# Start-up reordering: index and span loads first, node features loaded in five column blocks, and source-row products interleaved with the edge-count matmuls

A Trainium2 kernel in raw Bass, reviewed for correctness before it was run.

## The reference

~~~python
import numpy as np
import jax
import jax.numpy as jnp
def _softmax(x, axis=-1):
    return jax.nn.softmax(x, axis=axis)
def _gelu(x):
    return jax.nn.gelu(x, approximate=True)
def _silu(x):
    return jax.nn.silu(x)
def _sigmoid(x):
    return jax.nn.sigmoid(x)
def _layernorm(x, axis=-1, eps=1e-05):
    m = jnp.mean(x, axis=axis, keepdims=True)
    v = jnp.var(x, axis=axis, keepdims=True)
    return (x - m) / jnp.sqrt(v + eps)
def _scatter_add(tgt, idx, src, axis=0):
    return tgt.at[idx].add(src)
def _segment_sum(src, seg, n):
    return jax.ops.segment_sum(src, seg, n)
kernel_name = 'mk_gnn_resnorm_d2_gnn_r16_7bb477'
def setup_inputs(seed: int=0):
    np.random.seed(seed)
    _w = jnp.asarray
    def _rec_inputs():
        import jax
        import jax.numpy as jnp
        _gk = jax.random.key(seed)
        x = -8.776e-05 + 1 * jax.random.normal(jax.random.fold_in(_gk, 1), (625, 512), jnp.float32)
        src = jax.random.randint(jax.random.fold_in(_gk, 2), (10000,), 0, 625, jnp.int32)
        dst = jax.random.randint(jax.random.fold_in(_gk, 3), (10000,), 0, 625, jnp.int32)
        _o = jnp.argsort(dst, stable=True)
        src = src[_o]
        dst = dst[_o]
        edge_attr_128 = 0.000283511 + 1.00007 * jax.random.normal(jax.random.fold_in(_gk, 11), (10000, 128), jnp.float32)
        edge_type_2 = jax.random.randint(jax.random.fold_in(_gk, 13), (10000,), 0, 2, jnp.int32)
        return (x, src, dst, edge_attr_128, edge_type_2)
    x, src, dst, edge_attr_128, edge_type_2 = _rec_inputs()
    def _L0_gnn_setup():
        import jax, jax.numpy as jnp
        import numpy as np
        N, E = (625, 9375)
        HD, ED = (512, 128)
        BN_EPS = 1e-05
        key = jax.random.key(seed)
        ks = jax.random.split(key, 16)
        s = 0.02
        return {'h': jax.random.normal(ks[0], (N, HD), jnp.float32), 'edge_index': jax.random.randint(ks[1], (2, E), 0, N, jnp.int32), 'edge_attr': jax.random.normal(ks[2], (E, ED), jnp.float32), 'W1': jax.random.normal(ks[3], (HD, HD + ED), jnp.float32) * s, 'b1': jnp.zeros((HD,), jnp.float32), 'W2': jax.random.normal(ks[4], (HD, HD), jnp.float32) * s, 'b2': jnp.zeros((HD,), jnp.float32), 'W_ih': jax.random.normal(ks[5], (3 * HD, HD), jnp.float32) * s, 'W_hh': jax.random.normal(ks[6], (3 * HD, HD), jnp.float32) * s, 'b_ih': jnp.zeros((3 * HD,), jnp.float32), 'b_hh': jnp.zeros((3 * HD,), jnp.float32), 'gamma': jnp.ones((HD,), jnp.float32), 'beta': jnp.zeros((HD,), jnp.float32), 'run_mean': jnp.zeros((HD,), jnp.float32), 'run_var': jnp.ones((HD,), jnp.float32)}
    _L0_gnn_all = _L0_gnn_setup()
    _L0_gnn_in = {k: v for k, v in _L0_gnn_all.items() if k in ('W1', 'b1', 'W2', 'b2', 'W_ih', 'W_hh', 'b_ih', 'b_hh', 'gamma', 'beta', 'run_mean', 'run_var')}
    del _L0_gnn_all
    def _L1_gnn_setup():
        import jax, jax.numpy as jnp
        import numpy as np
        NUM_RELATIONS = 2
        NUM_BASES = 30
        HIDDEN = 512
        N_NODES = 625
        N_EDGES = 10000
        def rgcn_gate_layer(x, row, col, edge_type, basis, att, gate_w, root, bias):
            H = x.shape[1]
            w = jnp.einsum('rb,bio->rio', att, basis)
            x_j = x[col]
            msgs = []
            for r in range(NUM_RELATIONS):
                gate = jax.nn.sigmoid(x_j @ gate_w[r, :, 0])
                msgs.append(gate[:, None] * x_j @ w[r])
            msg = jnp.where((edge_type == 0)[:, None], msgs[0], msgs[1])
            agg = jax.ops.segment_sum(msg, row, num_segments=x.shape[0])
            return agg + x @ root + bias
        key = jax.random.key(seed)
        ks = jax.random.split(key, 16)
        H, R, B = (HIDDEN, NUM_RELATIONS, NUM_BASES)
        bound = 1.0 / np.sqrt(B * H)
        u = lambda k, shape: jax.random.uniform(k, shape, jnp.float32, -bound, bound)
        inp = {'x': jax.random.normal(ks[0], (N_NODES, H), jnp.float32), 'edge_index': jax.random.randint(ks[1], (2, N_EDGES), 0, N_NODES, jnp.int32), 'edge_type': jax.random.randint(ks[2], (N_EDGES,), 0, R, jnp.int32), 'basis1': u(ks[3], (B, H, H)), 'att1': u(ks[4], (R, B)), 'gate_w1': u(ks[5], (R, H, 1)), 'root1': u(ks[6], (H, H)), 'bias1': u(ks[7], (H,)), 'basis2': u(ks[8], (B, H, H)), 'att2': u(ks[9], (R, B)), 'gate_w2': u(ks[10], (R, H, 1)), 'root2': u(ks[11], (H, H)), 'bias2': u(ks[12], (H,))}
        return inp
    _L1_gnn_all = _L1_gnn_setup()
    _L1_gnn_in = {k: v for k, v in _L1_gnn_all.items() if k in ('basis1', 'att1', 'gate_w1', 'root1', 'bias1', 'basis2', 'att2', 'gate_w2', 'root2', 'bias2')}
    del _L1_gnn_all
    return {'x': x, 'src': src, 'dst': dst, 'edge_attr_128': edge_attr_128, 'edge_type_2': edge_type_2, 'L0_gnn_W1': _L0_gnn_in['W1'], 'L0_gnn_b1': _L0_gnn_in['b1'], 'L0_gnn_W2': _L0_gnn_in['W2'], 'L0_gnn_b2': _L0_gnn_in['b2'], 'L0_gnn_W_ih': _L0_gnn_in['W_ih'], 'L0_gnn_W_hh': _L0_gnn_in['W_hh'], 'L0_gnn_b_ih': _L0_gnn_in['b_ih'], 'L0_gnn_b_hh': _L0_gnn_in['b_hh'], 'L0_gnn_gamma': _L0_gnn_in['gamma'], 'L0_gnn_beta': _L0_gnn_in['beta'], 'L0_gnn_run_mean': _L0_gnn_in['run_mean'], 'L0_gnn_run_var': _L0_gnn_in['run_var'], 'L1_gnn_basis1': _L1_gnn_in['basis1'], 'L1_gnn_att1': _L1_gnn_in['att1'], 'L1_gnn_gate_w1': _L1_gnn_in['gate_w1'], 'L1_gnn_root1': _L1_gnn_in['root1'], 'L1_gnn_bias1': _L1_gnn_in['bias1'], 'L1_gnn_basis2': _L1_gnn_in['basis2'], 'L1_gnn_att2': _L1_gnn_in['att2'], 'L1_gnn_gate_w2': _L1_gnn_in['gate_w2'], 'L1_gnn_root2': _L1_gnn_in['root2'], 'L1_gnn_bias2': _L1_gnn_in['bias2']}
def reference(x, src, dst, edge_attr_128, edge_type_2, L0_gnn_W1, L0_gnn_b1, L0_gnn_W2, L0_gnn_b2, L0_gnn_W_ih, L0_gnn_W_hh, L0_gnn_b_ih, L0_gnn_b_hh, L0_gnn_gamma, L0_gnn_beta, L0_gnn_run_mean, L0_gnn_run_var, L1_gnn_basis1, L1_gnn_att1, L1_gnn_gate_w1, L1_gnn_root1, L1_gnn_bias1, L1_gnn_basis2, L1_gnn_att2, L1_gnn_gate_w2, L1_gnn_root2, L1_gnn_bias2):
    import jax
    import jax.numpy as jnp
    def _L0_gnn_ref(h, edge_index, edge_attr, W1, b1, W2, b2, W_ih, W_hh, b_ih, b_hh, gamma, beta, run_mean, run_var):
        import jax, jax.numpy as jnp
        import numpy as np
        N, E = (625, 9375)
        HD, ED = (512, 128)
        BN_EPS = 1e-05
        src, dst = (edge_index[0], edge_index[1])
        m_in = jnp.concatenate([h[src], edge_attr], axis=1)
        m = jax.nn.relu(m_in @ W1.T + b1) @ W2.T + b2
        agg = jax.ops.segment_sum(m, dst, num_segments=h.shape[0])
        gi = agg @ W_ih.T + b_ih
        gh = h @ W_hh.T + b_hh
        i_r, i_z, i_n = jnp.split(gi, 3, axis=1)
        h_r, h_z, h_n = jnp.split(gh, 3, axis=1)
        r = jax.nn.sigmoid(i_r + h_r)
        z = jax.nn.sigmoid(i_z + h_z)
        n = jnp.tanh(i_n + r * h_n)
        h_new = (1.0 - z) * n + z * h
        bn = gamma * (h_new - run_mean) * jax.lax.rsqrt(run_var + BN_EPS) + beta
        return h + bn
    def _L1_gnn_ref(x, edge_index, edge_type, basis1, att1, gate_w1, root1, bias1, basis2, att2, gate_w2, root2, bias2):
        import jax, jax.numpy as jnp
        import numpy as np
        NUM_RELATIONS = 2
        NUM_BASES = 30
        HIDDEN = 512
        N_NODES = 625
        N_EDGES = 10000
        def rgcn_gate_layer(x, row, col, edge_type, basis, att, gate_w, root, bias):
            H = x.shape[1]
            w = jnp.einsum('rb,bio->rio', att, basis)
            x_j = x[col]
            msgs = []
            for r in range(NUM_RELATIONS):
                gate = jax.nn.sigmoid(x_j @ gate_w[r, :, 0])
                msgs.append(gate[:, None] * x_j @ w[r])
            msg = jnp.where((edge_type == 0)[:, None], msgs[0], msgs[1])
            agg = jax.ops.segment_sum(msg, row, num_segments=x.shape[0])
            return agg + x @ root + bias
        row, col = (edge_index[0], edge_index[1])
        h = jax.nn.relu(rgcn_gate_layer(x, row, col, edge_type, basis1, att1, gate_w1, root1, bias1))
        out = rgcn_gate_layer(h, row, col, edge_type, basis2, att2, gate_w2, root2, bias2)
        return out
    edge_index = jnp.stack([src, dst])
    x = _layernorm(x + _L0_gnn_ref(x, edge_index, edge_attr_128, L0_gnn_W1, L0_gnn_b1, L0_gnn_W2, L0_gnn_b2, L0_gnn_W_ih, L0_gnn_W_hh, L0_gnn_b_ih, L0_gnn_b_hh, L0_gnn_gamma, L0_gnn_beta, L0_gnn_run_mean, L0_gnn_run_var), axis=-1)
    x = _layernorm(x + _L1_gnn_ref(x, edge_index, edge_type_2, L1_gnn_basis1, L1_gnn_att1, L1_gnn_gate_w1, L1_gnn_root1, L1_gnn_bias1, L1_gnn_basis2, L1_gnn_att2, L1_gnn_gate_w2, L1_gnn_root2, L1_gnn_bias2), axis=-1)
    return x
_drawn_inputs = setup_inputs
def setup_inputs(seed=0):
    import zlib
    import numpy as np
    out = dict(_drawn_inputs(seed))
    spreads = {'L0_gnn_b1': (0.0, 0.1),
     'L0_gnn_b2': (0.0, 0.1),
     'L0_gnn_b_ih': (0.0, 0.436),
     'L0_gnn_b_hh': (0.0, 0.635),
     'L0_gnn_gamma': (1.0, 0.2),
     'L0_gnn_beta': (0.0, 0.1),
     'L0_gnn_run_mean': (0.0, 0.1),
     'L0_gnn_run_var': (1.0, 0.6)}
    factors = {'L1_gnn_basis1': 8.0,
     'L1_gnn_att1': 8.0,
     'L1_gnn_gate_w1': 8.0,
     'L1_gnn_root1': 8.0,
     'L1_gnn_bias1': 8.0,
     'L1_gnn_basis2': 8.0,
     'L1_gnn_att2': 8.0,
     'L1_gnn_gate_w2': 8.0,
     'L1_gnn_root2': 7.264,
     'L1_gnn_bias2': 8.0}
    for name, (base, spread) in spreads.items():
        noise = np.random.default_rng([zlib.crc32(name.encode()), seed]).standard_normal(out[name].shape)
        drawn = base * np.exp(spread * noise) if base else spread * noise
        out[name] = jnp.asarray(drawn.astype(out[name].dtype))
    for name, factor in factors.items():
        out[name] = (out[name] * factor).astype(out[name].dtype)
    return out
~~~

## The kernel before

This version passed the check below.

Parts that the change does not touch are left out, as marked.

~~~python
from contextlib import ExitStack
import numpy as np
import concourse.bass as bass
from concourse import mybir
from concourse.alu_op_type import AluOpType as ALU
ACT = mybir.ActivationFunctionType
AX = mybir.AxisListType
F32 = mybir.dt.float32
F32R = mybir.dt.float32r
F16 = mybir.dt.float16
BF16 = mybir.dt.bfloat16
I32 = mybir.dt.int32
P = 128
N = 625
NT = 5
NP = NT * P
E = 10000
ET = 80
H = 512
KT = H // P
ED = 128
BASES = 30
REL = 2
UNIT = 4
UNITS = ET // UNIT
TURN = 4
TURNS = UNITS // TURN
EA_BANKS = (5, 7, 6, 6)
QTR = 4
BK = BASES * QTR
CONSTS = 8
WT = H // (QTR * 16)
HALF = NP // 2
RN = REL * NP
EXACT = 4096
GPACK = 32
PACK = 8
BN_EPS = 1e-5
LN_EPS = 1e-5
SLOTS = 2
def plan_jobs():
# ... lines 42 to 46 left out
    def source(layer, n):
        return [(("xT", layer, n), "A"), (("gate", layer, n), "A")]
    for n in range(NT):
        jobs += [(("r", n), "A"), composed.pop(0), (("z", n), "A")]
# ... lines 51 to 81 left out
def gnn_kernel(nc, t):
    jobs = Jobs()
    ctx = ExitStack()
    with ctx:
        def sb(name, shape, dt=F32):
            return ctx.enter_context(nc.sbuf_tensor(name, shape, dt))
        def sem(name):
            return ctx.enter_context(nc.semaphore(name))
        x_sb = sb("x_sb", [P, NT, H])
        xT = sb("xT", [P, KT, NP])
        x1 = sb("x1", [P, NT, H])
        with nc.sbuf_tensor("CT", [P, NT, RN], F32) as CT:
# ... lines 94 to 96 left out
        R = sb("R", [P, NT * H])
        RT = sb("RT", [P, KT, NP])
# ... lines 99 to 101 left out
        with nc.sbuf_tensor("X", [P, 14 * 1024], F32) as X:
            pass
        with (nc.sbuf_tensor("x_kept", [P, 4608], F32),
              nc.sbuf_tensor("rhi", [P, 2, UNIT, H], F32R) as rhi,
              nc.sbuf_tensor("rlo", [P, 2, UNIT, H], F32R) as rlo,
              nc.sbuf_tensor("oh", [P, 2, UNIT, P], F32R) as oh):
# ... lines 108 to 115 left out
        iota = sb("iota", [P, RN], F16)
        ident = sb("ident", [P, P])
        esrc = sb("esrc", [P, ET], I32)
        edst = sb("edst", [P, ET], I32)
        etyp = sb("etyp", [P, ET], I32)
        dstf = sb("dstf", [P, ET])
        keyf = sb("keyf", [P, ET])
        srcf = sb("srcf", [P, ET])
        drow = sb("drow", [ET, P], I32)
        span = sb("span", [ET, 2])
        tab = work[0:1, 0:3 * NT * ET].rearrange("p (q j t) -> p q j t", q=3, j=NT)
        has = work[0:1, 1200:1600].rearrange("p (j t) -> p j t", j=NT)
        has2 = work[0:1, 1600:2000].rearrange("p (j t) -> p j t", j=NT)
        sprow = sb("sprow", [1, 2, ET])
        uspan = sb("uspan", [1, 3, UNITS])
        winf = sb("winf", [1, UNITS + 1])
# ... lines 132 to 136 left out
        gspan = sb("gspan", [1, 3, NT], I32)
        rows = ev[0:1].rearrange("p s n -> p (s n)")
        gbias = W2T[0:2].rearrange("p k n -> p (k n)")[:, 0:3 * H]
        rbias = bn[0:1]
# ... lines 141 to 154 left out
        ps = ctx.enter_context(nc.psum_tensor("ps", [P, 8, 512], F32))
        flat = ps[:].rearrange("p b n -> p (b n)")
        eaT = X[:, 0:1024].rearrange("p (s n) -> p s n", s=2)
        gat = X[:, 1024:3072].rearrange("p (s n) -> p s n", s=UNIT)
        pre = x1[:, 0:UNIT]
        W1bT = X[:, 4096:4608]
        W1aT = X[:, 4608:6656].rearrange("p (k n) -> p k n", k=KT)
        u_sb = X[:, 6656:9216].rearrange("p (k n) -> p k n", k=NT)
        ohs = X[:, 9216:11776].bitcast(BF16).rearrange("p (s n) -> p s n", s=UNIT)
        ohd = X[:, 11776:12032].bitcast(BF16).rearrange("p (s n) -> p s n", s=UNIT)
        drowf = X[0:ET, 14032:14160]
        WihT = X[:, 0:6144].rearrange("p (k n) -> p k n", k=KT)
        WhhT = X[:, 6144:12288].rearrange("p (k n) -> p k n", k=KT)
# ... lines 168 to 170 left out
        h1 = x_sb
        root = [xT[:, :, 0:H], W2T[:, :, :]]
        idx_in = sem("idx_in")
        span_in = sem("span_in")
        const_in = sem("const_in")
        u_in = sem("u_in")
        x_in = sem("x_in")
        w1b_in = sem("w1b_in")
        rows_in = sem("rows_in")
        w2_in = sem("w2_in")
        gbias_in = sem("gbias_in")
# ... lines 182 to 194 left out
        sel_ready = sem("sel_ready")
        span_ready = sem("span_ready")
        span_row = sem("span_row")
        spans_in_sbuf = sem("spans_in_sbuf")
        hot_ready = sem("hot_ready")
# ... lines 200 to 202 left out
        u_acc = sem("u_acc")
        u_drained = sem("u_drained")
        ea_done = sem("ea_done")
        pre_ready = sem("pre_ready")
        hi_ready = sem("hi_ready")
        lo_ready = sem("lo_ready")
        oh_ready = sem("oh_ready")
        oh_free = sem("oh_free")
        sums_done = sem("sums_done")
        r_acc = sem("r_acc")
        var_ready = sem("var_ready")
        std_ready = sem("std_ready")
        r_drained = sem("r_drained")
        bank_full = sem("bank_full")
        drained = {"A": sem("act_drained"), "V": sem("dve_drained")}
        basis_used = sem("basis_used")
        n_ready = sem("n_ready")
        x1_sum = sem("x1_sum")
        sd_ready = sem("sd_ready")
        x1_ready = sem("x1_ready")
        cnt_ready = sem("cnt_ready")
        m_hi_ready = sem("m_hi_ready")
        flag_ready = sem("flag_ready")
        ct_rounded = sem("ct_rounded")
        out_ready = sem("out_ready")
        def drained_by(eng, name):
            e, n = jobs.drains[name]
            eng.wait_ge(drained[e], n)
        def full(eng, name):
            eng.wait_ge(bank_full, jobs.at[name] + 1)
        def windows(eng, tile):
            v = eng.value_load(wins[0:1, bass.ds(tile, 1)], min_val=0, max_val=PACK * PACK * (NT + 1) * UNITS)
            first = (v % PACK).with_bounds(min_val=0, max_val=NT - 1)
            end = (v // PACK % PACK).with_bounds(min_val=1, max_val=NT)
            return [first, end, v // (PACK * PACK)]
        def unit_span(eng, j):
            v = eng.value_load(gspan[0:1, 2, j:j + 1], min_val=0, max_val=GPACK * GPACK * (NT + 2) * UNITS)
            first = (v % GPACK).with_bounds(min_val=0, max_val=UNITS - 1)
            end = (v // GPACK % GPACK).with_bounds(min_val=1, max_val=UNITS)
            return [first, end, v // (GPACK * GPACK)]
        block = ctx.enter_context(nc.Block())
        @block.sync
        def _(sp):
            sp.dma_start(xT[:], t["xT"]).then_inc(u_in, 16)
            sp.dma_start(W1aT, t["W1aT"]).then_inc(u_in, 16)
            sp.dma_start(rows, t["rows"]).then_inc(rows_in, 16)
            for a, b in ((drow[:], t["dstrow"]), (tab, t["tab"]), (ident[:], t["ident"])):
                sp.dma_start(a, b).then_inc(span_in, 16)
            for a, b in ((esrc, t["src"]), (edst, t["dst"]), (etyp, t["typ"]), (iota, t["iota"])):
                sp.dma_start(a[:], b).then_inc(idx_in, 16)
            for a, b in ((pick, t["pick"]), (maskc, t["maskc"]), (att, t["att"]), (gw, t["gw"])):
                sp.dma_start(a[:], b).then_inc(const_in, 16)
            for i, a in enumerate(t["bn"]):
                sp.dma_start(bn_rows[:, i], a.broadcast_to([P, H])).then_inc(const_in, 16)
            sp.dma_start(W1bT, t["W1bT"]).then_inc(w1b_in, 16)
            sp.dma_start(x_sb[:], t["x"]).then_inc(x_in, 16)
            sp.dma_start(W2T[:], t["W2T"]).then_inc(w2_in, 16)
            def load_basis(c):
                layer, tile, half = c // (2 * WT), c // 2 % WT, c % 2
                if c >= SLOTS:
                    old = c - SLOTS
                    if old % 2:
                        full(sp, ("w", old // (2 * WT), old // 2 % WT))
                    else:
                        sp.wait_ge(basis_used, old // 2 + 1)
                src = t["basis"][layer].rearrange(
                    "b (c w g h s) o -> (b c) w g h (s o)", c=QTR, w=WT, g=4, h=2)[:, tile, :, half]
                sp.dma_start(basis[:, c % SLOTS].rearrange("p g s o -> p g (s o)"),
                             src).then_inc(basis_in[c % SLOTS], 16)
            for c in range(SLOTS):
                load_basis(c)
            for n in range(NT):
                sp.wait_ge(u_drained, n + 1)
                sp.dma_start(t["u"][n * P:(n + 1) * P, :], u_sb[:, n]).then_inc(u_out, 16)
            with sp.Fori(0, UNITS // 2) as it:
                for s in range(2):
                    sp.wait_ge(ea_done, it * (2 * UNIT) + UNIT * (s + 1))
                    sp.dma_start(eaT[:, s], t["eaT"][:, bass.ds(it * (2 * UNIT * P) + s * H, H)]
                                 ).then_inc(ea_in[s], 16)
            sp.wait_ge(r_drained, NT)
            sp.dma_start(WihT, t["WihT"]).then_inc(gru_in, 16)
            sp.dma_start(WhhT, t["WhhT"]).then_inc(gru_in, 16)
            nb = SLOTS
            for name, _ in jobs.list:
                if name[0] == "w":
                    _, layer, tile = name
                    for _ in range(2):
                        if nb < 2 * WT * 2:
                            load_basis(nb)
                            nb += 1
                    drained_by(sp, name)
                    sp.dma_start(t["w"][layer][tile], ev[:, tile % 2]).then_inc(w_out[tile % 2], 16)
                    if tile == WT - 1:
                        for s in range(2):
                            sp.wait_ge(w_out[s], 16 * (layer + 1) * WT // 2)
                        if layer == 1:
                            sp.wait_ge(x1_ready, NT)
                        for r in range(REL):
                            for k in range(KT):
                                src = t["w"][layer].rearrange(
                                    "w (g r c s) o -> r c (w g) s o", g=4, r=REL, c=QTR)[r, k]
                                sp.dma_start(w_sb[layer][:, r, k], src).then_inc(w_in[layer], 16)
                if name == ("agg", KT - 1, 1):
                    full(sp, name)
                    sp.dma_start(gbias, t["gbias"]).then_inc(gbias_in, 16)
                if name == ("in", NT - 1):
                    full(sp, name)
                    sp.dma_start(root[0], t["root"][0]).then_inc(root_in[0], 16)
                    sp.dma_start(root[1], t["root"][1]).then_inc(root_in[1], 16)
                    sp.wait_ge(x1_ready, NT)
                    sp.dma_start(rbias, t["rbias"]).then_inc(rbias_in, 16)
            for n in range(NT):
                sp.wait_ge(out_ready, n + 1)
                sp.dma_start(t["out"][n * P:(n + 1) * P, :], h1[:, n]).then_inc(y_out, 16)
            sp.wait_ge(y_out, 16 * NT)
            sp.wait_ge(u_out, 16 * NT)
        @block.gpsimd
        def _(pool):
            pool.wait_ge(idx_in, 64)
            pool.wait_ge(u_out, 16 * NT)
            for e in range(ET):
                pool.wait_ge(pre_ready, e + 1)
                nc.gpsimd.indirect_dma_start(
                    gat[:, e % 4], None, t["u"][:, :],
                    bass.IndirectOffsetOnAxis(ap=esrc[:, e:e + 1], axis=0)).then_inc(gat_in[e % 4], 16)
        @block.scalar
        def _(act):
            for n in range(NT):
                act.wait_ge(u_acc, n + 1)
                nc.scalar.copy(u_sb[:, n], ps[:, 5 + n % 3]).then_inc(u_drained, 1)
            for j in range(NT):
                act.wait_ge(ct_acc, j + 1)
                b = 3 * (j % 2) * 512
                nc.scalar.copy(CT[:, j], flat[:, b:b + RN]).then_inc(ct_drained, 1)
            act.wait_ge(var_ready, 1)
            nc.scalar.activation(bn[:, 0], bn[:, 1], ACT.Sqrt).then_inc(std_ready, 1)
            with act.Fori(0, UNITS // 2) as it:
                for h in range(2):
                    act.wait_ge(sums_done, it * 2 + h + 1)
                    for s in range(UNIT):
                        act.wait_ge(pre_ready, it * (2 * UNIT) + h * UNIT + s + 5)
                        nc.scalar.activation(rhi[:, h, s], pre[:, s], ACT.Relu).then_inc(hi_ready, 1)
            for n in range(NT):
                act.wait_ge(r_acc, 1)
                nc.scalar.copy(R_v[:, n], ps[:, n]).then_inc(r_drained, 1)
            nw = 0
            for name, e in jobs.list:
                kind = name[0]
                bank = ps[:, jobs.bank(name)]
                if kind == "w":
                    if nw >= 2:
                        act.wait_ge(w_out[nw % 2], 16 * (nw // 2))
                if e == "A":
                    full(act, name)
                    if kind == "RT":
                        ins = nc.scalar.copy(RT[:, :, name[1] * P:(name[1] + 1) * P],
                                             bank.rearrange("p (k n) -> p k n", k=KT))
                    elif kind == "agg":
                        ins = nc.scalar.copy(aggT[:, name[1], 0:HALF], bank[:, 0:HALF])
                    elif kind in "rz":
                        if name[1] >= 1:
                            act.wait_ge(x1_sum, name[1])
                        ins = nc.scalar.activation(gru[:, "rz".index(kind)], bank, ACT.Sigmoid)
                    elif kind == "w":
                        ins = nc.scalar.copy(ev[:, nw % 2], bank)
                        nw += 1
                    elif kind == "xT":
                        ins = nc.scalar.copy(RT[:, :, name[2] * P:(name[2] + 1) * P],
                                             bank.rearrange("p (k n) -> p k n", k=KT))
                    elif kind == "gate":
                        ins = nc.scalar.activation(gate[:, name[1], 2 * name[2]:2 * name[2] + 2],
                                                   bank[:, 0:REL], ACT.Sigmoid)
                    elif kind == "out":
                        ins = nc.scalar.activation(h1[:, name[2]], bank, ACT.Relu)
                    ins.then_inc(drained["A"], 1)
                if name == ("agg", KT - 1, 1):
                    act.wait_ge(flag_ready, 1)
                    many = act.value_load(flag[0:1, 0:1], min_val=0, max_val=1)
                    with act.If(many < 1):
                        for n in range(NT):
                            nc.scalar.copy(CT_r[:, n], CT[:, n]).then_inc(ct_rounded, 1)
                    with act.If(many > 0):
                        act.nop().then_inc(ct_rounded, NT)
# ... lines 386 to 406 left out
        def _(dve):
# ... lines 408 to 421 left out
            step(dve.tensor_copy(drowf, drow[:]))
            dve.tensor_reduce(span[:, 0:1], drowf, AX.X, ALU.min)
            dve.tensor_reduce(span[:, 1:2], drowf, AX.X, ALU.max).then_inc(span_ready, 1)
            dve.wait_ge(idx_in, 64)
            dve.tensor_copy(srcf[:], esrc[:])
# ... lines 427 to 429 left out
            step(dve.tensor_tensor(keyf[:], keyf[:], srcf[:], ALU.add))
            dve.wait_ge(span_row, 1)
            step(dve.tensor_copy(sprow[:, 0:2], ps[0:1, 4, 0:2 * ET].rearrange("p (q t) -> p q t", q=2)))
            by_unit = sprow[:, 0:2].rearrange("p q (u s) -> p q u s", s=UNIT)
            dve.tensor_reduce(uspan[:, 0], by_unit[:, 0], AX.X, ALU.min)
# ... lines 435 to 443 left out
            dve.tensor_tensor(wins[:], winp[:, 2], uspan[:, 0], ALU.add)
            rows_of = [sprow[:, q:q + 1, :].broadcast_to([1, NT, ET]) for q in range(2)]
            dve.tensor_tensor(has, rows_of[0], tab[:, 0], ALU.is_le)
            step(dve.tensor_tensor(has2, rows_of[1], tab[:, 0], ALU.is_ge))
# ... lines 448 to 451 left out
            step(dve.tensor_reduce(gspf[:, 1], has, AX.X, ALU.max))
            step(dve.tensor_scalar(gspf[:, 0], gspf[:, 0], -1.0, float(ET), ALU.mult, ALU.add))
            step(dve.tensor_scalar(gspf[:, 0], gspf[:, 0], float(ET - 1), None, ALU.min))
            step(nc.vector.scalar_tensor_tensor(out=gspf[:, 1], in0=gspf[:, 0], scalar=1.0,
                                                in1=gspf[:, 1], op0=ALU.add, op1=ALU.max))
# ... lines 457 to 495 left out
            def add_rows(it, h, tiles):
                for s in tiles:
# ... lines 498 to 500 left out
                    dve.wait_ge(lo_ready, e + 1)
                    dve.tensor_tensor(pre[:, s], ps[:, EA_BANKS[s]], gat[:, s], ALU.add
                                      ).then_inc(pre_ready, 1)
            def split(it, h, tiles):
# ... lines 505 to 537 left out
            with dve.Fori(0, TURNS - 1) as it:
                turn(it)
            turn(TURNS - 1, last=True)
            dve.wait_ge(ct_drained, NT)
            for n in range(NT):
                last = dve.tensor_reduce(cnt[:, n:n + 1], CT[:, n], AX.X, ALU.add)
            last.then_inc(cnt_ready, 1)
            def layer_norm(rows_in, rows_out, turn, done):
                dve_bn = dve.bn_stats(stat[:, 0], rows_in)
                step(dve_bn)
                dve.bn_aggr(mv[:, 0], stat[:, 0]).then_inc(x1_sum, 1)
                dve.wait_ge(sd_ready, turn + 1)
                step(dve.reciprocal(sd[:, 0, 1:2], sd[:, 0, 0:1]))
                dve.tensor_scalar(rows_out, rows_in, mv[:, 0, 0:1], sd[:, 0, 1:2], ALU.subtract,
                                  ALU.mult).then_inc(done, 1)
            for name, e in jobs.list:
                kind = name[0]
                bank = ps[:, jobs.bank(name)]
                if e == "V":
                    full(dve, name)
# ... lines 558 to 567 left out
                        ins = dve.tensor_tensor(gru[:, 2], bank, gru[:, 0], ALU.mult)
                    elif kind == "in":
                        drained_by(dve, ("hn", name[1]))
                        ins = dve.tensor_tensor(gru[:, 2], bank, gru[:, 2], ALU.add)
                    elif kind == "M":
                        _, layer, m, r = name
                        dve.wait_ge(m_hi_ready, layer * NT * REL + m * REL + r + 1)
                        ins = nc.vector.scalar_tensor_tensor(
                            out=Mlo[:, m, r], in0=bank, scalar=gate[:, layer, 2 * m + r:2 * m + r + 1],
                            in1=Mhi[:, m, r].bitcast(F32), op0=ALU.mult, op1=ALU.subtract)
                    elif kind == "out":
                        ins = dve.tensor_tensor(h1[:, name[2]], bank, x1[:, name[2]], ALU.add)
                    ins.then_inc(drained["V"], 1)
                if kind == "in":
                    n = name[1]
                    drained_by(dve, name)
                    dve.wait_ge(n_ready, n + 1)
                    drained_by(dve, ("z", n))
                    dve.wait_ge(x_in, 16)
                    step(dve.tensor_tensor(gru[:, 2], x_sb[:, n], gru[:, 3], ALU.subtract))
                    step(dve.tensor_tensor(gru[:, 2], gru[:, 1], gru[:, 2], ALU.mult))
                    step(dve.tensor_tensor(gru[:, 3], gru[:, 2], gru[:, 3], ALU.add))
                    step(dve.tensor_tensor(gru[:, 2], gru[:, 3], bn[:, 0], ALU.mult))
                    step(dve.tensor_tensor(gru[:, 2], gru[:, 2], bn[:, 1], ALU.add))
                    step(nc.vector.scalar_tensor_tensor(out=gru[:, 3], in0=x_sb[:, n], scalar=2.0,
                                                        in1=gru[:, 2], op0=ALU.mult, op1=ALU.add))
                    layer_norm(gru[:, 3], x1[:, n], n, x1_ready)
                if name == ("cnt", 1):
                    drained_by(dve, name)
                    step(dve.tensor_reduce(flagf[:], cntrow[0:1, 0:NP], AX.X, ALU.max))
                    dve.tensor_scalar(flag[:], flagf[:], float(EXACT), None, ALU.is_gt).then_inc(flag_ready, 1)
                if kind == "out" and name[1] == 1:
                    drained_by(dve, name)
                    layer_norm(h1[:, name[2]], h1[:, name[2]], NT + name[2], out_ready)
        @block.tensor
        def _(pe):
            pe.nop().then_inc(hot_free, UNIT + UNITS * UNIT)
            pe.nop().then_inc(oh_free, UNIT + NT * UNIT)
            pe.wait_ge(u_in, 32)
            pe.wait_ge(rows_in, 16)
            pe.wait_ge(setup_ready, 1)
            for n in range(NT):
                if n >= 3:
                    pe.wait_ge(u_drained, n - 2)
                bank = ps[:, 5 + n % 3]
                pe.matmul(bank, ones[0:1, :], rows[0:1, 0:H], start=True, stop=False)
                for k in range(KT):
                    mm = pe.matmul(bank, xT[:, k, n * P:(n + 1) * P], W1aT[:, k], start=False,
                                   stop=(k == KT - 1))
                mm.then_inc(u_acc, 1)
                if n == 0:
                    pe.wait_ge(span_ready, 1)
                    for q in range(2):
                        mm = pe.matmul(ps[0:1, 4, q * ET:(q + 1) * ET], span[:, q:q + 1], ident[0:ET, 0:ET],
                                       start=True, stop=True)
                    mm.then_inc(span_row, 1)
            pe.wait_ge(spans_in_sbuf, 1)
            ahead = unit_span(pe, 0)
            for j in range(NT):
                if j == 1:
                    pe.wait_ge(u_drained, NT)
                if j >= 2:
                    pe.wait_ge(ct_drained, j - 1)
                banks = [ps[:, 3 * (j % 2) + c, 0:min(512, RN - 512 * c)] for c in range(3)]
                for bank in banks:
                    pe.matmul(bank, zer[:, 0:P], zer[:, 0:bank.shape[1]], start=True, stop=True)
                (first, end, before), ahead = ahead, unit_span(pe, (j + 1) % NT)
                with pe.Fori(first, end) as g:
                    for s in range(UNIT):
                        pe.wait_ge(hot_ready, (g + before) * UNIT + s + 1)
                        for c, bank in enumerate(banks):
                            mm = pe.matmul(bank, ohd[:, s], ohs[:, s, 512 * c:512 * c + bank.shape[1]],
                                           start=False, stop=True, skip_group_check=True)
                        mm.then_inc(hot_free, 1)
                pe.matmul(banks[2], zer[:, 0:P], zer[:, 0:banks[2].shape[1]], start=False, stop=True,
                          skip_group_check=True).then_inc(ct_acc, 1)
            pe.wait_ge(ct_drained, NT)
            pe.wait_ge(u_drained, NT)
            pe.wait_ge(w1b_in, 16)
            for n in range(NT):
                pe.matmul(ps[:, n], zer[:, 0:P], zer, start=True, stop=True)
            pe.nop().then_inc(ea_done, 2 * UNIT)
            pe.nop().then_inc(sums_done, 2)
            def attributes(it, h, s):
                if s == 0:
                    pe.wait_ge(ea_in[h % 2], (it * (TURN // 2) + h // 2 + 1) * 16)
                pe.wait_ge(pre_ready, it * (TURN * UNIT) + h * UNIT + s + (1, 1, 2, 4)[s])
                pe.matmul(ps[:, EA_BANKS[s]], eaT[:, h % 2, s * P:(s + 1) * P], W1bT,
                          start=True, stop=True).then_inc(ea_done, 1)
            def sums(it, h, span):
                first, end, before = span
                with pe.Fori(first, end) as j:
                    into = ps[:, bass.ds(j, 1)].rearrange("p b n -> p (b n)")
                    pe.wait_ge(lo_ready, it * (TURN * UNIT) + (h + 2) * UNIT)
                    for s in range(UNIT):
                        pe.wait_ge(oh_ready, (j + before) * UNIT + s + 1)
                        pe.matmul(into, oh[:, h % 2, s], rhi[:, h % 2, s], start=False, stop=True, skip_group_check=True)
                        pe.matmul(into, oh[:, h % 2, s], rlo[:, h % 2, s], start=False, stop=True, skip_group_check=True
                                  ).then_inc(oh_free, 1)
                pe.matmul(ps[:, 0, 0:64], zer[:, 0:P], zer[:, 0:64], start=False, stop=True,
                          skip_group_check=True).then_inc(sums_done, 1)
            def unit(it, h):
                attributes(it, h + 1, 0)
                attributes(it, h + 1, 1)
                span = windows(pe, it * TURN + h)
                attributes(it, h + 1, 2)
                sums(it, h, span)
                attributes(it, h + 1, 3)
            for s in range(UNIT):
                attributes(0, 0, s)
            with pe.Fori(0, TURNS - 1) as it:
                for h in range(TURN):
                    unit(it, h)
            for h in range(TURN - 1):
                unit(TURNS - 1, h)
            sums(TURNS - 1, TURN - 1, windows(pe, UNITS - 1))
            pe.matmul(ps[:, 7, 0:64], zer[:, 0:P], zer[:, 0:64], start=True, stop=True).then_inc(r_acc, 1)
            nb = 0
            for n, (name, _) in enumerate(jobs.list):
                kind = name[0]
                bank = ps[:, jobs.bank(name)]
                if n >= 8:
                    drained_by(pe, jobs.list[n - 8][0])
# ... lines 691 to 693 left out
                if kind == "RT":
                    pe.wait_ge(r_drained, NT)
                    for k in range(KT):
                        mm = pe.transpose(bank[:, k * P:(k + 1) * P], R_v[:, name[1], k * P:(k + 1) * P],
                                          ident[:])
                elif kind == "cnt":
                    pe.wait_ge(cnt_ready, 1)
                    a, b = ((0, 3), (3, NT))[name[1]]
                    for m in range(a, b):
                        mm = pe.matmul(bank[0:1, (m - a) * P:(m - a + 1) * P], cnt[:, m:m + 1], ident[:],
                                       start=True, stop=True)
                elif kind == "agg":
                    _, o, h = name
# ... lines 707 to 711 left out
                    cols = slice(h * HALF, (h + 1) * HALF)
                    pe.matmul(bank[:, 0:HALF], rows[0:1, H + o * P:H + (o + 1) * P], cntrow[0:1, cols],
                              start=True, stop=False)
                    for k in range(KT):
                        mm = pe.matmul(bank[:, 0:HALF], W2T[:, k, o * P:(o + 1) * P], RT[:, k, cols],
                                       start=False, stop=(k == KT - 1))
                elif kind in ("r", "z", "hn", "in"):
# ... lines 719 to 726 left out
                    K = 2 if kind in "rz" else 1
                    if kind == "hn":
                        pe.matmul(bank, pick[:], gbias[:, cols], start=True, stop=False)
                    else:
                        pe.matmul(bank, ones[0:K, :], gbias[0:K, cols], start=True, stop=False)
                    parts = [(aggT, WihT)] * (kind != "hn") + [(xT, WhhT)] * (kind != "in")
                    for i, (a, w) in enumerate(parts):
                        for k in range(KT):
                            mm = pe.matmul(bank, a[:, k, m * P:(m + 1) * P], w[:, k, cols], start=False,
                                           stop=(i == len(parts) - 1 and k == KT - 1))
                elif kind == "w":
                    _, layer, tile = name
                    pe.wait_ge(sel_ready, 1)
                    for half in range(2):
                        pe.wait_ge(basis_in[nb % SLOTS], 16 * (nb // SLOTS + 1))
                        for s2 in range(2):
                            s = 2 * half + s2
                            for g in range(4):
                                mm = pe.matmul(bank[32 * g:32 * g + 32], sel[:, layer, s],
                                               basis[:, nb % SLOTS, g, s2], start=(s == 0), stop=(s == 3),
                                               tile_position=(0, 32 * g))
                        if half == 0:
                            mm.then_inc(basis_used, 1)
                        nb += 1
                elif kind == "xT":
                    _, layer, m = name
                    if layer == 0:
# ... lines 754 to 758 left out
                    for k in range(KT):
                        mm = pe.transpose(bank[:, k * P:(k + 1) * P], src[:, m, k * P:(k + 1) * P], ident[:])
                elif kind == "gate":
                    _, layer, m = name
                    drained_by(pe, ("xT", layer, m))
                    pe.wait_ge(const_in, 16 * CONSTS)
                    for k in range(KT):
                        mm = pe.matmul(bank[:, 0:REL], RT[:, k, m * P:(m + 1) * P], gw[:, layer, k],
                                       start=(k == 0), stop=(k == KT - 1))
                elif kind == "M":
                    _, layer, m, r = name
                    drained_by(pe, ("xT", layer, m))
                    if (m, r) == (0, 0):
                        pe.wait_ge(w_in[layer], 16 * REL * KT)
                    for k in range(KT):
                        mm = pe.matmul(bank, RT[:, k, m * P:(m + 1) * P], w_sb[layer][:, r, k],
                                       start=(k == 0), stop=(k == KT - 1))
                elif kind == "out":
                    _, layer, m = name
                    if m == 0:
                        pe.wait_ge(ct_rounded, NT)
                        pe.wait_ge(root_in[layer], 16)
                        pe.wait_ge(rbias_in, 16)
                    pe.matmul(bank, ones[0:1, :], rbias[0:1, layer], start=True, stop=False)
                    for k in range(KT):
                        pe.matmul(bank, RT[:, k, m * P:(m + 1) * P], root[layer][:, k], start=False, stop=False)
                    def sources(counts, dt):
                        for q in range(NT * REL):
# ... lines 787 to 789 left out
                            for half in (Mhi, Mlo):
                                last = q == NT * REL - 1 and half is Mlo
                                mm = pe.matmul(bank, counts[:, n, r * NP + m * P:r * NP + (m + 1) * P],
                                               half[:, n, r].bitcast(dt), start=False, stop=last)
                        mm.then_inc(bank_full, 1)
                    with pe.If(many < 1):
                        sources(CT_r, F32R)
                    with pe.If(many > 0):
                        sources(CT, F32)
                    continue
                mm.then_inc(bank_full, 1)
def kernel(**inputs):
    import concourse.bacc as bacc
# ... lines 803 to 805 left out
    def edge_columns(v, fill):
        return np.ascontiguousarray(np.concatenate([v, np.full(ET * P - E, fill, v.dtype)]).reshape(ET, P).T)
    def k_tiles(m):
        return np.ascontiguousarray(m.reshape(-1, P, m.shape[1]).transpose(1, 0, 2))
    x = np.concatenate([a["x"], np.zeros((NP - N, H), f32)])
    ea = np.concatenate([a["edge_attr_128"], np.zeros((ET * P - E, ED), f32)])
    W1 = a["L0_gnn_W1"]
    arrays = {
        "src": edge_columns(a["src"], NP - 1),
        "dst": edge_columns(a["dst"], NP - 1),
        "dstrow": np.ascontiguousarray(edge_columns(a["dst"], NP - 1).T),
        "tab": np.stack(np.broadcast_arrays(np.arange(NT, dtype=f32)[:, None], np.arange(1, ET + 1, dtype=f32),
                                            np.arange(ET, 0, -1, dtype=f32)))[None],
        "typ": edge_columns(a["edge_type_2"], 0),
        "x": k_tiles(x),
        "xT": k_tiles(x.T),
        "eaT": np.ascontiguousarray(ea.T),
        "W1aT": k_tiles(W1[:, :H].T),
        "W1bT": np.ascontiguousarray(W1[:, H:].T),
        "W2T": k_tiles(a["L0_gnn_W2"].T),
        "WihT": k_tiles(a["L0_gnn_W_ih"].T),
        "WhhT": k_tiles(a["L0_gnn_W_hh"].T),
        "rows": np.concatenate([a["L0_gnn_b1"], a["L0_gnn_b2"]])[None],
        "gbias": np.stack([a["L0_gnn_b_ih"], a["L0_gnn_b_hh"]]),
        "rbias": np.stack([a["L1_gnn_bias1"], a["L1_gnn_bias2"]])[None],
# ... lines 831 to 842 left out
        "iota": np.tile(np.arange(RN, dtype=np.float16), (P, 1)),
        "ident": np.eye(P, dtype=f32),
        "pick": np.stack([np.zeros(P, f32), np.ones(P, f32)]),
        "maskc": np.tile(np.eye(QTR, dtype=f32), (BASES, 1)),
# ... lines 847 to 849 left out
    t = {k[3:]: nc.dram_tensor(k, v.shape, mybir.dt.from_np(v.dtype), kind="ExternalInput").ap()
# ... lines 851 to 854 left out
    t["u"] = nc.dram_tensor("u_rows", (NP, H), F32, kind="Internal").ap()
    w = [nc.dram_tensor(f"w_layer{i}", (WT, P, H), F32, kind="Internal").ap() for i in range(2)]
    t["w"] = w
    t["out"] = nc.dram_tensor("out_rows", (NP, H), F32, kind="ExternalOutput").ap()
# ... lines 859 to 862 left out
~~~

## The change

The change shortens the kernel's start. The small span and index tables are loaded first so that DVE can begin the edge spans and one-hots at once, and `xT` follows in five column blocks so that the tensor engine can start on a node tile once its block has arrived. Only two of the five source-row products run before the count matmuls. The other three are placed after count tiles 0, 1 and 2, alternating between PSUM banks 6 and 7, and ScalarE drains them between its copies of the counts.

~~~diff
--- before.py
+++ after.py
@@ -242,15 +242,16 @@
             return [first, end, v // (GPACK * GPACK)]
         block = ctx.enter_context(nc.Block())
         @block.sync
         def _(sp):
-            sp.dma_start(xT[:], t["xT"]).then_inc(u_in, 16)
-            sp.dma_start(W1aT, t["W1aT"]).then_inc(u_in, 16)
-            sp.dma_start(rows, t["rows"]).then_inc(rows_in, 16)
             for a, b in ((drow[:], t["dstrow"]), (tab, t["tab"]), (ident[:], t["ident"])):
                 sp.dma_start(a, b).then_inc(span_in, 16)
             for a, b in ((esrc, t["src"]), (edst, t["dst"]), (etyp, t["typ"]), (iota, t["iota"])):
                 sp.dma_start(a[:], b).then_inc(idx_in, 16)
+            sp.dma_start(rows, t["rows"]).then_inc(rows_in, 16)
+            sp.dma_start(W1aT, t["W1aT"]).then_inc(u_in, 16)
+            for n in range(NT):
+                sp.dma_start(xT[:, :, n * P:(n + 1) * P], t["xT"][:, :, n * P:(n + 1) * P]).then_inc(u_in, 16)
             for a, b in ((pick, t["pick"]), (maskc, t["maskc"]), (att, t["att"]), (gw, t["gw"])):
                 sp.dma_start(a[:], b).then_inc(const_in, 16)
             for i, a in enumerate(t["bn"]):
                 sp.dma_start(bn_rows[:, i], a.broadcast_to([P, H])).then_inc(const_in, 16)
@@ -326,15 +327,19 @@
                     gat[:, e % 4], None, t["u"][:, :],
                     bass.IndirectOffsetOnAxis(ap=esrc[:, e:e + 1], axis=0)).then_inc(gat_in[e % 4], 16)
         @block.scalar
         def _(act):
-            for n in range(NT):
+            def drain_u(n):
                 act.wait_ge(u_acc, n + 1)
-                nc.scalar.copy(u_sb[:, n], ps[:, 5 + n % 3]).then_inc(u_drained, 1)
+                nc.scalar.copy(u_sb[:, n], ps[:, 6 + n % 2]).then_inc(u_drained, 1)
+            drain_u(0)
+            drain_u(1)
             for j in range(NT):
                 act.wait_ge(ct_acc, j + 1)
                 b = 3 * (j % 2) * 512
                 nc.scalar.copy(CT[:, j], flat[:, b:b + RN]).then_inc(ct_drained, 1)
+                if j + 2 < NT:
+                    drain_u(j + 2)
             act.wait_ge(var_ready, 1)
             nc.scalar.activation(bn[:, 0], bn[:, 1], ACT.Sqrt).then_inc(std_ready, 1)
             with act.Fori(0, UNITS // 2) as it:
                 for h in range(2):
@@ -602,31 +607,30 @@
         @block.tensor
         def _(pe):
             pe.nop().then_inc(hot_free, UNIT + UNITS * UNIT)
             pe.nop().then_inc(oh_free, UNIT + NT * UNIT)
-            pe.wait_ge(u_in, 32)
             pe.wait_ge(rows_in, 16)
             pe.wait_ge(setup_ready, 1)
-            for n in range(NT):
-                if n >= 3:
-                    pe.wait_ge(u_drained, n - 2)
-                bank = ps[:, 5 + n % 3]
+            pe.wait_ge(span_ready, 1)
+            for q in range(2):
+                mm = pe.matmul(ps[0:1, 4, q * ET:(q + 1) * ET], span[:, q:q + 1], ident[0:ET, 0:ET],
+                               start=True, stop=True)
+            mm.then_inc(span_row, 1)
+            def source_rows(n):
+                pe.wait_ge(u_in, 16 * (n + 2))
+                if n >= 2:
+                    pe.wait_ge(u_drained, n - 1)
+                bank = ps[:, 6 + n % 2]
                 pe.matmul(bank, ones[0:1, :], rows[0:1, 0:H], start=True, stop=False)
                 for k in range(KT):
                     mm = pe.matmul(bank, xT[:, k, n * P:(n + 1) * P], W1aT[:, k], start=False,
                                    stop=(k == KT - 1))
                 mm.then_inc(u_acc, 1)
-                if n == 0:
-                    pe.wait_ge(span_ready, 1)
-                    for q in range(2):
-                        mm = pe.matmul(ps[0:1, 4, q * ET:(q + 1) * ET], span[:, q:q + 1], ident[0:ET, 0:ET],
-                                       start=True, stop=True)
-                    mm.then_inc(span_row, 1)
+            source_rows(0)
+            source_rows(1)
             pe.wait_ge(spans_in_sbuf, 1)
             ahead = unit_span(pe, 0)
             for j in range(NT):
-                if j == 1:
-                    pe.wait_ge(u_drained, NT)
                 if j >= 2:
                     pe.wait_ge(ct_drained, j - 1)
                 banks = [ps[:, 3 * (j % 2) + c, 0:min(512, RN - 512 * c)] for c in range(3)]
                 for bank in banks:
@@ -640,8 +644,10 @@
                                            start=False, stop=True, skip_group_check=True)
                         mm.then_inc(hot_free, 1)
                 pe.matmul(banks[2], zer[:, 0:P], zer[:, 0:banks[2].shape[1]], start=False, stop=True,
                           skip_group_check=True).then_inc(ct_acc, 1)
+                if j + 2 < NT:
+                    source_rows(j + 2)
             pe.wait_ge(ct_drained, NT)
             pe.wait_ge(u_drained, NT)
             pe.wait_ge(w1b_in, 16)
             for n in range(NT):
~~~

## The check

The check is the build for the chip, then a run in the instruction-level simulator with its race detector on. The run must end, and the outputs must be finite and agree with the reference within bounds. The ways it can end:

A. it passes
B. a data race: two accesses to the same memory (SBUF, PSUM or DRAM) that nothing orders, a PSUM bank conflict among them
C. a semaphore race: a wait that different increments can meet, or an increment or clear that is not ordered with a wait and can change what the wait sees
D. deadlock or hang: instructions wait on each other for ever, whether the build finds the cycle, the simulator stops, or the run times out
E. NaN or inf turns up in an output or on the way
F. wrong values: finite, but they differ from the reference by more than the check allows
G. a read of memory that was never written or still holds another tile's data, or an access out of bounds
H. the build refuses the kernel: no space, an operand or instruction that the hardware rules do not allow, or a check of the builder such as low-precision accumulation
I. the chip stops the program with an error

## The review, before the run

**DMA loads and `u_in` (least trust).** Before, `u_in` received two increments of 16 and its one wait was `pe.wait_ge(u_in, 32)`. That is the whole total, so landing order did not matter.

Now six DMAs add to it: `W1aT`, then five blocks of `xT`. All are issued on the sync queue with no wait between them, for a total of 96. PE waits for `16 * (n + 2)`: 32, 48, 64, 80 and 96.

The wait for 32 is meant to say "`W1aT` and block 0 have landed". Any 32 of the 96 units satisfy it: blocks 1 and 2 complete, or partial engine completions spread over all six DMAs. The Trainium skill's DMA page says that each DMA's 16 is a sum over engines finishing independently, that completion is not FIFO per issuing engine, and that in-flight DMAs should not share a semaphore for partial waits.

Only the last wait, 96, is sound. The first four can pass while `W1aT` (2048 columns, the largest load) or the needed `xT` block is still being written. PE would then read bytes that nothing orders with the write. No other wait covers this: `rows_in`, `setup_ready` and `span_ready` do not concern these loads.

The rest of the visible kernel avoids this form. `gat_in[e % 4]`, `ea_in[s]`, `basis_in[c % SLOTS]` and `w_out[tile % 2]` keep a semaphore per slot. `u_out`, `y_out`, `idx_in`, `const_in` and `w_in[layer]` are awaited at their full sums.

**PSUM banks: safe.** Count tiles use banks 0–2 for even `j` and 3–5 for odd `j`. Source rows now use `ps[:, 6 + n % 2]`, so removing the `j == 1` wait on `u_drained` is justified. The span row in bank 4 is read by DVE before `spans_in_sbuf`, which PE awaits before the count loop.

**Reuse of banks 6 and 7: safe.** `source_rows(n)` waits for `u_drained >= n - 1`, which is the drain of tile `n - 2` from the same bank. The attribute matmuls on banks 5–7 come after `pe.wait_ge(u_drained, NT)`.

**Deadlock: none found.**
- PE order is u0, u1, c0, u2, c1, u3, c2, u4, c3, c4.
- ACT order is u0, u1, c0, u2, c1, u3, c2, u4, c3, c4, the same sequence.
- `source_rows(4)` needs three drains. The third follows the copy of count tile 0, which needs only `ct_acc` 1.
- PE at `j = 2` needs `ct_drained` 1, available by then.
- The span matmuls now come first and need `span_ready`. That depends on loads at the head of the sync queue.
- The sync engine's loop over `u_drained` blocks only later loads; the visible count stage needs none of them.

**Counts: safe.** `u_acc` and `u_drained` reach 5, `ct_acc` and `ct_drained` reach 5, and `span_row` reaches 1. Each has one producing engine working in order.

**Aliases in `X`: safe.** `rhi` starts at column 4608 and overlays `W1aT` and `u_sb`. It is written only after `pre_ready`, which comes after the gathers, and those wait for `u_out` at `16 * NT`. `ohs` starts at 9216, where `u_sb` ends.

**Shapes and numerics: safe.** The slices `[:, :, n * P:(n + 1) * P]` match on both sides as 128×4×128 and tile 640 columns exactly. The arithmetic and accumulation order are unchanged. Later users of `xT` come after PE's wait for 96.

The likely first report is therefore the wait on `u_in` that different DMA completions can meet. A detector that looks first at memory would report the write of `W1aT` or `xT` against PE's read.

A 8%, B 8%, C 79%, D 2%, E 0.5%, F 0.5%, G 1%, H 0.5%, I 0.5%

Forecast: C

## The result

The version failed with a semaphore race.

~~~text
SemaphoreRace: PE (I-2638) waits for semaphore $103 u_in >= 32, which can be met by SP (I-60) (incremented it to 16), SP (I-61) (incremented it to 32) and also by SP (I-64) (incremented it to 80), SP (I-65) (incremented it to 96): on hardware the wait may pass after either.
~~~

## The repair

A later version passed the same check. Against the failing version:

~~~diff
--- before.py
+++ after.py
@@ -167,19 +167,20 @@
         WhhT = X[:, 6144:12288].rearrange("p (k n) -> p k n", k=KT)
         gru = X[:, 12288:14336].rearrange("p (s n) -> p s n", s=4)
         aggT = R[:, :].rearrange("p (k n) -> p k n", k=KT)
         R_v = R[:, :].rearrange("p (m n) -> p m n", m=NT)
         h1 = x_sb
         root = [xT[:, :, 0:H], W2T[:, :, :]]
         idx_in = sem("idx_in")
         span_in = sem("span_in")
         const_in = sem("const_in")
-        u_in = sem("u_in")
+        w1a_in = sem("w1a_in")
+        xt_in = [sem(f"xt_in{n}") for n in range(NT)]
         x_in = sem("x_in")
         w1b_in = sem("w1b_in")
         rows_in = sem("rows_in")
         w2_in = sem("w2_in")
         gbias_in = sem("gbias_in")
         rbias_in = sem("rbias_in")
         gru_in = sem("gru_in")
         ea_in = [sem(f"ea_in{i}") for i in range(2)]
         gat_in = [sem(f"gat_in{i}") for i in range(4)]
@@ -242,21 +243,22 @@
             return [first, end, v // (GPACK * GPACK)]
         block = ctx.enter_context(nc.Block())
         @block.sync
         def _(sp):
             for a, b in ((drow[:], t["dstrow"]), (tab, t["tab"]), (ident[:], t["ident"])):
                 sp.dma_start(a, b).then_inc(span_in, 16)
             for a, b in ((esrc, t["src"]), (edst, t["dst"]), (etyp, t["typ"]), (iota, t["iota"])):
                 sp.dma_start(a[:], b).then_inc(idx_in, 16)
             sp.dma_start(rows, t["rows"]).then_inc(rows_in, 16)
-            sp.dma_start(W1aT, t["W1aT"]).then_inc(u_in, 16)
+            sp.dma_start(W1aT, t["W1aT"]).then_inc(w1a_in, 16)
             for n in range(NT):
-                sp.dma_start(xT[:, :, n * P:(n + 1) * P], t["xT"][:, :, n * P:(n + 1) * P]).then_inc(u_in, 16)
+                sp.dma_start(xT[:, :, n * P:(n + 1) * P], t["xT"][:, :, n * P:(n + 1) * P]
+                             ).then_inc(xt_in[n], 16)
             for a, b in ((pick, t["pick"]), (maskc, t["maskc"]), (att, t["att"]), (gw, t["gw"])):
                 sp.dma_start(a[:], b).then_inc(const_in, 16)
             for i, a in enumerate(t["bn"]):
                 sp.dma_start(bn_rows[:, i], a.broadcast_to([P, H])).then_inc(const_in, 16)
             sp.dma_start(W1bT, t["W1bT"]).then_inc(w1b_in, 16)
             sp.dma_start(x_sb[:], t["x"]).then_inc(x_in, 16)
             sp.dma_start(W2T[:], t["W2T"]).then_inc(w2_in, 16)
             def load_basis(c):
                 layer, tile, half = c // (2 * WT), c // 2 % WT, c % 2
@@ -610,19 +612,20 @@
             pe.nop().then_inc(oh_free, UNIT + NT * UNIT)
             pe.wait_ge(rows_in, 16)
             pe.wait_ge(setup_ready, 1)
             pe.wait_ge(span_ready, 1)
             for q in range(2):
                 mm = pe.matmul(ps[0:1, 4, q * ET:(q + 1) * ET], span[:, q:q + 1], ident[0:ET, 0:ET],
                                start=True, stop=True)
             mm.then_inc(span_row, 1)
             def source_rows(n):
-                pe.wait_ge(u_in, 16 * (n + 2))
+                pe.wait_ge(w1a_in, 16)
+                pe.wait_ge(xt_in[n], 16)
                 if n >= 2:
                     pe.wait_ge(u_drained, n - 1)
                 bank = ps[:, 6 + n % 2]
                 pe.matmul(bank, ones[0:1, :], rows[0:1, 0:H], start=True, stop=False)
                 for k in range(KT):
                     mm = pe.matmul(bank, xT[:, k, n * P:(n + 1) * P], W1aT[:, k], start=False,
                                    stop=(k == KT - 1))
                 mm.then_inc(u_acc, 1)
             source_rows(0)
~~~

## Why

**The lines.** The version before put two loads on `u_in`, `xT` and `W1aT`, and its only wait was `pe.wait_ge(u_in, 32)`. That value is the total of both, so the order of landing could not matter.

The change splits `xT` into five blocks and keeps all six loads on one semaphore:

- `sp.dma_start(W1aT, t["W1aT"]).then_inc(u_in, 16)`
- the loop over `n` that loads `xT[:, :, n * P:(n + 1) * P]`, also with `.then_inc(u_in, 16)`

The total is now 96. PE waits part-way with `pe.wait_ge(u_in, 16 * (n + 2))`, which gives 32, 48, 64, 80 and 96. Nothing on the sync queue waits between the six loads, so all six can be in flight together.

**The message.** Only `n = 0` gives the value 32, so the reported wait is the one in `source_rows(0)`. In code order the six increments bring `u_in` to 16, 32, 48, 64, 80 and 96:

| Instruction | Reaches | Load |
|---|---|---|
| I-60 | 16 | `W1aT` |
| I-61 | 32 | block 0 |
| I-64 | 80 | block 3 |
| I-65 | 96 | block 4 |

The wait is meant to stand for `W1aT` and block 0. If the loads of blocks 3 and 4 finish first, they bring 32 units just as well. PE then starts `source_rows(0)`, which reads `xT[:, k, n * P:(n + 1) * P]` and `W1aT[:, k]`, although the wait does not show that either has landed. `rows_in`, `setup_ready` and `span_ready` were awaited earlier, but they are separate semaphores, and no line shown ties them to these loads.

By the same arithmetic the waits for 48, 64 and 80 are open too. The wait for 96 is the total and is sound. The run reports only the first.

**The repair.** It replaces `u_in` with `w1a_in` and a list `xt_in`, one semaphore per block. Each receives one load of 16. PE waits `pe.wait_ge(w1a_in, 16)` and `pe.wait_ge(xt_in[n], 16)`. Each wait now needs the whole count of exactly one load, so no other load can meet it.

This cures the fault: the loads still run together and PE still starts block by block, but each product is ordered behind the data it reads. After `source_rows(4)` PE has waited on all five blocks, so later PE reads of `xT` stay covered. The wait on `w1a_in` recurs in every call; after the first it has no effect, and it does no harm.

The rest of the change has nothing to do with the report, and the passing version keeps it: the move to `ps[:, 6 + n % 2]`, `drain_u`, the earlier span matmuls, the removed wait at `j == 1` and the earlier index loads.

**Not settled.** The message lists blocks 3 and 4 as rivals and does not say why blocks 1 and 2 are absent. It does not show that PE read old bytes in this run. A single wait for 96 ahead of `source_rows(0)` should also order the reads, at the price of the staged start (not run).

## On a chip

It could do harm on a chip. The Trainium skill's DMA page says that a load runs on up to 16 engines that finish independently and are counted by the semaphore, and it reports stale data in one trn2 test program where two DMAs in flight shared a semaphore. Here PE could multiply bytes of `W1aT` or `xT` that had not landed and give wrong source rows without an error; how often the timing would allow that is not shown.

## The review in hindsight

The forecast was right, and it put the fault in the right place. The deciding step was to set the waits against the total: "Any 32 of the 96 units satisfy it: blocks 1 and 2 complete, or partial engine completions spread over all six DMAs." That is the report in substance, though the tool named blocks 3 and 4 as the rivals.

Two further steps made it firm. It noted why the old wait had been sound, because 32 "is the whole total, so landing order did not matter". It also pointed to the kernel's own habit elsewhere, such as `gat_in[e % 4]` and `basis_in[c % SLOTS]`, which the repair follows with `xt_in[n]`.

It weighed a data race as the other possible first report, since PE's reads are unordered with the writes as well. The tool reported the wait.

The lines it cleared (banks 6 and 7, the order of PE and ScalarE, the removed wait at `j == 1`) remain unchanged in the version that passed. No real flaw shows.

## What to carry to other kernels

When one load is split into several on the same semaphore, compare every wait with the sum of all increments, landed or in flight, that can reach the semaphore before the wait passes. A wait at the full sum does not depend on which load lands first, but a wait at a partial sum of loads that can be in flight together names no particular load, even when all loads leave one queue in order. To start work as each piece arrives, give each piece its own semaphore and wait on it before the piece is read, as this repair did.
